# A change to a kernel

A Trainium2 kernel in raw Bass. Each change is traced through the code before it is run; then its result is given, and at the end why.

## The inputs

From the reference program:

~~~python
kernel_name = 'mk_macaron_d1_jaxref_r8_235b13'
~~~

The reference program's inputs, by name, type and shape:

~~~text
L0_attn_x: float32 [8, 512, 128]
L0_attn_Wq: float32 [128, 1024]
L0_attn_Wk: float32 [128, 1024]
L0_attn_Wv: float32 [128, 1024]
L0_attn_Wproj: float32 [1024, 128]
L0_attn_q_rms_w: float32 [64]
L0_attn_k_rms_w: float32 [64]
L0_attn_omega: float32 [16]
L0_attn_u: float32 [16, 64]
L0_ffn_W1: float32 [512, 128]
L0_ffn_b1: float32 [512]
L0_ffn_W2: float32 [128, 512]
L0_ffn_b2: float32 [128]
L0_ffn_scale: float32 []
~~~

## The kernel

This version passes the check below. Parts that the changes do not touch are left out, as marked.

~~~python
import math
from contextlib import ExitStack
import concourse.bass as bass
from concourse import mybir
ALU = mybir.AluOpType
ACT = mybir.ActivationFunctionType
AX = mybir.AxisListType
F32 = mybir.dt.float32
F16 = mybir.dt.float16
BF16 = mybir.dt.bfloat16
P = 128
LN_EPS = 1e-5
RMS_EPS = 1e-5
U_EPS = 1e-6
W_UP = 64.0
QKV_UP = 16.0
MASKED = -60000.0
EXP_SET = "natural_log_exp_and_others"
LAST, THIS, NEXT = -1, 0, 1
# ... lines 20 to 39 stand in the diff
     ("yt", 3, THIS), ("v", 0, 1, NEXT), ("gate", 0, NEXT), ("t", 0, NEXT), ("t", 1, NEXT)],
    [("s", 9, THIS), ("pl", 9, THIS), ("gr", 0, NEXT), ("pv", 8, THIS), ("t", 2, NEXT), ("t", 3, NEXT),
     ("h", "c", LAST), ("v", 0, 2, NEXT), ("v", 0, 3, NEXT)],
# ... lines 43 to 49 stand in the diff
     ("qk", 1, 3, NEXT), ("yt", 5, THIS), ("a", 6, NEXT), ("qkn", 1, 2, NEXT), ("qkn", 1, 3, NEXT)],
    [("s", 14, THIS), ("pl", 14, THIS), ("gl", 1, NEXT), ("pv", 13, THIS), ("a", 7, NEXT), ("gate", 1, NEXT)],
    [("s", 15, THIS), ("wp", 2, THIS), ("nm", 0, NEXT), ("yt", 6, THIS), ("pl", 15, THIS), ("t", 4, NEXT),
     ("t", 5, NEXT), ("pv", 14, THIS), ("t", 6, NEXT)],
]
BODY = sum(SLOTS, [])
PART = {
    "lead": [s for s in BODY if s[-1] == NEXT],
    "first": [s for s in BODY if s[-1] != LAST],
    "body": BODY,
    "final": [s for s in BODY if s[-1] != NEXT],
    "tail": [s for s in BODY if s[-1] == LAST],
}
# ... lines 63 to 73 stand in the diff
def macaron(nc: bass.Bass, x, Wq, Wk, Wv, Wproj, q_rms_w, k_rms_w, omega, u, W1, b1, W2, b2, scale, out):
    B, T, C = x.shape
    H, D = u.shape
    HD = H * D
    F = W1.shape[0]
    TB = T // P
    FB = F // P
# ... lines 81 to 86 stand in the diff
    assert units("body") % len(RING) == 0
    REGION = {0: (0, 512), 1: (512, 384), 3: (896, 128), 2: (1024, 256)}
    SCOLS = 1280
    SBANK = [((0,), 0, 512), ((1, 3), 512, 512), ((2,), 1024, 256)]
    with ExitStack() as ctx:
        def sb(name, shape, dt=F32):
            return ctx.enter_context(nc.sbuf_tensor(name, shape, dt))
        def sem(name):
            return ctx.enter_context(nc.semaphore(name))
        ps = ctx.enter_context(nc.psum_tensor("ps", [P, 8, 512], F32))
        Y_BANK = 3
        ident = sb("ident", [P, P])
        ident16 = sb("ident16", [P, P], F16)
        causal16 = sb("causal16", [P, P], F16)
# ... lines 101 to 107 stand in the diff
        wqkv_h = sb("wqkv_h", [P, 3 * HD], F16)
        wqkv_l = sb("wqkv_l", [P, 3 * HD], F16)
        wp_h = sb("wp_h", [P, NP, C], F16)
        wp_l = sb("wp_l", [P, NP, C], F16)
        wu = sb("wu", [P, H])
# ... lines 113 to 120 stand in the diff
        kw = sb("kw", [P, 1])
        qws = sb("qws", [P, 1])
        kws = sb("kws", [P, 1])
        om = sb("om", [P, H])
# ... lines 125 to 129 left out
        x_in = sb("x_in", [P, TB, C])
        x_1 = sb("x_1", [P, TB, C])
        x_att = sb("x_att", [P, TB, C])
        x_2 = sb("x_2", [P, TB, C])
        x_out = sb("x_out", [P, TB, C])
        NORMS = ("a", "att", "c")
        stats = {n: sb(f"stats_{n}", [P, TB, 6]) for n in NORMS}
        mv = {n: sb(f"mv_{n}", [P, TB, 2]) for n in NORMS}
        veps = {n: sb(f"veps_{n}", [P, TB]) for n in NORMS}
        lnv = {n: sb(f"lnv_{n}", [P, TB]) for n in NORMS}
        rstd = {n: sb(f"rstd_{n}", [P, TB]) for n in NORMS}
        z = {n: sb(f"z_{n}", [P, TB, C]) for n in ("a", "att")}
# ... lines 142 to 150 stand in the diff
        hid = sb("hid", [P, FB, T])
        hid_l = sb("hid_l", [P, FB, T], F16)
        sq = sb("sq", [P, 2, 2, 512])
        ss = sb("ss", [P, TB, 2 * HH])
        ssl = sb("ssl", [P, TB, 2 * HH])
        rs = sb("rs", [P, TB, 2 * HH])
        qkn = sb("qkn", [P, 2, HH // 2, TB * P])
        v_buf = sb("v_buf", [P, 2 * TB * H * (D + 1)], F16)
        v_hl = v_buf[:, :].rearrange("p (a t h n) -> p a t h n", a=2, t=TB, h=H)
        q1 = sb("q1", [P, H, T], F16)
        k1 = sb("k1", [P, H, T], F16)
        q2 = sb("q2", [P, H, T], F16)
        k2 = sb("k2", [P, H, T], F16)
# ... lines 164 to 169 left out
        gate = sb("gate", [P, TB, HH])
# ... lines 171 to 186 left out
        hid_h = hid[:, :, :].bitcast(BF16)[:, :, 1::2]
# ... lines 188 to 197 left out
        s_wffn = sem("s_wffn")
        s_wload = sem("s_wload")
        s_unit = sem("s_unit")
        s_const = sem("s_const")
        s_icol = sem("s_icol")
        s_rows16 = sem("s_rows16")
# ... lines 204 to 220 left out
        s_grow = sem("s_grow")
        s_mrow = sem("s_mrow")
        s_var = {n: sem(f"s_var_{n}") for n in NORMS}
        s_lnv = {n: sem(f"s_lnv_{n}") for n in NORMS}
# ... lines 225 to 230 stand in the diff
        s_sq = sem("s_sq")
        s_sqsum = sem("s_sqsum")
        s_ssl = sem("s_ssl")
        s_rs = sem("s_rs")
# ... lines 235 to 249 left out
        def row_of(a):
            return a.rearrange("(o n) -> o n", o=1)
        class Part:
            def __init__(self, part, before, rounds=0):
                self.part, self.before, self.rounds = part, before, rounds
# ... lines 255 to 261 stand in the diff
            def bank(self, stage, i=0):
                return ps[:, RING[self.unit(stage, i)[0]], :]
            def room(self, eng, stage, i=0):
                r, uses = self.unit(stage, i)
                if not (isinstance(uses, int) and uses == 0):
                    eng.wait_ge(work_taken[r], uses)
            def full(self, eng, stage, i=0):
                r, uses = self.unit(stage, i)
                eng.wait_ge(work_full[r], uses + 1)
            def taken(self, eng, stage, i=0, then=None):
                r, uses = self.unit(stage, i)
                if then is None or self.unit(then)[0] != r:
                    eng.wait_ge(work_taken[r], uses + 1)
            def filled_by(self, ins, stage, i=0):
                ins.then_inc(work_full[self.unit(stage, i)[0]], 1)
            def taken_by(self, ins, stage, i=0):
                ins.then_inc(work_taken[self.unit(stage, i)[0]], 1)
        def run(eng, do, at_part=None):
            def stages(part, b):
                for s in PART[part.part]:
                    if s[0] in do:
                        do[s[0]](part, s, b + s[-1], *s[1:-1])
            n = units("lead")
            stages(Part("lead", 0), -1)
            stages(Part("first", n), 0)
            n += units("first")
            if at_part:
                at_part("body")
            with eng.Fori(1, B - 1) as b:
                stages(Part("body", n, (b - 1) * (units("body") // len(RING))), b)
            if at_part:
                at_part("final")
            n += (B - 2) * units("body")
            stages(Part("final", n), B - 1)
            stages(Part("tail", n + units("final")), B)
        @block.sync
        def _(sp):
            sp.dma_start(w1ld, W1.rearrange("(a p) n -> p a n", p=P)).then_inc(s_wffn, 16)
# ... lines 300 to 306 stand in the diff
                sp.dma_start(ub, row_of(u.rearrange("h d -> (h d)")).broadcast_to([P, HD])).then_inc(s_wload, 16)
                sp.dma_start(kwb[:, :], row_of(k_rms_w).broadcast_to([P, D])).then_inc(s_wload, 16)
                for i, w in enumerate((Wq, Wk, Wv)):
                    sp.dma_start(wld[:, i * HD:(i + 1) * HD], w).then_inc(s_wload, 16)
                sp.dma_start(wpl, Wproj.rearrange("(a p) n -> p a n", p=P)).then_inc(s_wload, 16)
                for n in range(2):
                    sp.dma_start(qw[n * D:(n + 1) * D, :], q_rms_w.rearrange("(p o) -> p o", o=1)).then_inc(s_unit, 16)
                    sp.dma_start(kw[n * D:(n + 1) * D, :], k_rms_w.rearrange("(p o) -> p o", o=1)).then_inc(s_unit, 16)
                sp.wait_ge(s_rows16, 1)
                sp.dma_start(q1[GROW:GROW + 4, :, :], rows16[0:4, :].unsqueeze(1).broadcast_to([4, H, T])).then_inc(s_rows, 16)
                sp.wait_ge(s_zeros, 1)
                sp.dma_start(k1[MROW:MROW + 1, :, :], rows16[4:5, :].unsqueeze(1).broadcast_to([1, H, T])).then_inc(s_rows, 16)
            def load_x(part, s, b, n):
                if n == "a":
                    if not (isinstance(b, int) and b == 0):
# ... lines 322 to 327 stand in the diff
                        sp.dma_start(dst[:, hf * HH + n:(hf + 1) * HH:2, :],
                                     qkn16[n * D:(n + 1) * D, j, :, lo * T:(lo + 1) * T]).then_inc(done, 16)
                sp.wait_ge(s_hi, b * H + (hf + 1) * HH)
                place(q1[0:D, :, :], 0, 0, s_grow)
                place(k1[0:D, :, :], 1, 0, s_grow)
                part.taken(sp, ("gr", *s[1:]))
                for r in range(4):
                    sp.dma_start(k1[GROW + r:GROW + r + 1, hf * HH:(hf + 1) * HH, :],
# ... lines 336 to 338 left out
                part.taken(sp, ("t", 4 * hf + 3, s[-1]), 1)
                place(q2[D:P, :, :], 0, 1, s_dup)
                place(k2[0:D, :, :], 1, 1, s_dup)
            def max_rows(part, s, b, hf):
                part.taken(sp, s)
                sp.dma_start(q1[MROW:MROW + 1, hf * HH:(hf + 1) * HH, :], nmt[:, :]).then_inc(s_mrow, 16)
            def rows_and_parts(part, s, b, hf):
                gate_rows(part, ("gr", *s[1:]), b, hf)
# ... lines 347 to 357 stand in the diff
            g = nc.gpsimd
            g.memset(ident[:, :], 0.0).then_inc(s_const, 1)
# ... lines 360 to 366 stand in the diff
                   allow_small_or_imprecise_dtypes=True).then_inc(s_icol, 1)
            for t, n in ((rms_eps, RMS_EPS), (half, 0.5)):
                g.memset(t[:, :], n).then_inc(s_const, 1)
# ... lines 370 to 376 stand in the diff
            g.affine_select(out=causal16[:, :], in_=causal16[:, :], compare_op=ALU.is_ge, fill=MASKED, base=0,
# ... lines 378 to 388 stand in the diff
            def gate_weights(part, s, b):
                u3 = ub.rearrange("p (h n) -> p h n", h=H)
                uk3 = uk.rearrange("p (h n) -> p h n", h=H)
                k3 = wld[:, HD:2 * HD].rearrange("p (h n) -> p h n", h=H)
                pool.wait_ge(s_wload, 16 * 6)
                g.tensor_tensor(uk3, k3, u3, ALU.mult).then_inc(s_uk, 1)
                pool.wait_ge(s_uk, 1)
                g.tensor_tensor(uk3, uk3, kwb[:, :].unsqueeze(1).broadcast_to([P, H, D]), ALU.mult).then_inc(s_uk, 1)
# ... lines 397 to 399 left out
            def prepared(part, s, b):
                pool.wait_ge(s_prepared, 1)
            def exponentials_lo(part, s, b, h):
                n = b * H + h
                if not (isinstance(n, int) and n < 2):
                    pool.wait_ge(s_pv, n - 1)
                for j, (_, col, width) in enumerate(SBANK):
                    pool.wait_ge(s_exp, n * 3 + j + 1)
# ... lines 408 to 414 stand in the diff
            def hidden_lo(part, s, b, n):
                for r in range(FB):
                    part.taken(pool, s, r)
                    g.tensor_tensor(hid_l[:, r, :], hid[:, r, :], hid_h[:, r, :], ALU.subtract).then_inc(s_hid_l[n], 1)
            def over_rms(part, s, b, hf, t):
                pool.wait_ge(s_rs, (b * 2 + hf) * TB + t + 1)
                for j in range(2):
                    qk = qkn[:, j, :, t * P:(t + 1) * P].rearrange("p i (h n) -> p i h n", n=D)
                    r = rs[:, t, j * HH:(j + 1) * HH].rearrange("p (i h) -> p i h", h=2)
                    g.tensor_tensor(qk, qk, r.unsqueeze(3).broadcast_to([P, HH // 2, 2, D]), ALU.mult).then_inc(s_qkn, 1)
            run(pool, {"weights": gate_weights, "prepare": length_of_u, "prepared": prepared, "pl": exponentials_lo,
                       "qkn": over_rms, "m": weights_lo, "h": hidden_lo})
        @block.scalar
        def _(act):
# ... lines 429 to 433 left out
            a.activation(om_n[:, :], om_e[:, :], ACT.Ln, bias=1.0).then_inc(s_oml, 1)
            act.wait_ge(s_setup, 1)
            def attention_weights(part, s, b):
                act.wait_ge(s_wload, 16 * 6)
                a.activation(wqkv_h[:, :], wld, ACT.Copy, scale=QKV_UP).then_inc(s_whi, 1)
                a.activation(wp_h[:, :, :], wpl, ACT.Copy, scale=W_UP).then_inc(s_whi, 1)
# ... lines 440 to 451 stand in the diff
                    part.full(act, s, r)
# ... lines 453 to 462 stand in the diff
                    act.wait_ge(s_grow, g * 128)
                    act.wait_ge(s_dup, g * 128)
                blk = g * TB + t
                for j in range(2):
                    part.full(act, s, j)
                    if not (isinstance(blk, int) and blk < 2):
                        act.wait_ge(s_sqsum, (blk - 2) * 2 + j + 1)
                    a.activation(sq[:, t % 2, j, :], part.bank(s, j), ACT.Square).then_inc(s_sq, 1)
                    part.taken_by(a.activation(qkn[:, j, :, t * P:(t + 1) * P],
                                               part.bank(s, j).rearrange("p (i n) -> p i n", n=P), ACT.Copy), s, j)
            def inverse_rms(part, s, b, hf, t):
                blk = (b * 2 + hf) * TB + t
                act.wait_ge(s_sqsum, blk * 2 + 2)
                a.activation(ssl[:, t, :], ss[:, t, :], ACT.Ln, bias=rms_eps[:, :],
                             scale=1.0 / (D * QKV_UP * QKV_UP)).then_inc(s_ssl, 1)
                act.wait_ge(s_ssl, blk + 1)
                a.activation(rs[:, t, :], ssl[:, t, :], ACT.Exp, scale=-0.5).then_inc(s_rs, 1)
            def inverse_root(part, s, b, n):
# ... lines 481 to 483 left out
                a.activation(rstd[n][:, :], lnv[n][:, :], ACT.Exp, scale=-0.5).then_inc(s_rstd[n], 1)
            def gate_softplus(part, s, b, hf):
# ... lines 486 to 488 left out
                a.activation(lgl[:, :, :], lge[:, :, :], ACT.Ln, bias=1.0).then_inc(s_lgl, 1)
            def hi_parts(part, s, b, p):
                for j, w in enumerate((qws, kws)):
                    part.full(act, s, j)
                    a.activation(qkn16[:, j, p % 4, 0:T], part.bank(s, j), ACT.Identity, scale=w[:, :]).then_inc(s_hi, 1)
            def v_hi(part, s, b, j, t):
                part.full(act, s)
                a.activation(v_hl[:, 0, t, j * HH:(j + 1) * HH, 0:D], part.bank(s).rearrange("p (h n) -> p h n", n=D),
                             ACT.Copy).then_inc(s_v_h, 1)
            def exponentials(part, s, b, h):
                n = b * H + h
                if not (isinstance(n, int) and n < 2):
                    act.wait_ge(s_pv, n - 1)
                for j, (_, col, width) in enumerate(SBANK):
                    if not (isinstance(n, int) and n < 2):
                        act.wait_ge(s_pt_l, (n - 2) * 3 + j + 1)
                    act.wait_ge(s_s_ps, n * 3 + j + 1)
                    c = slice(col, col + width)
                    a.activation(pt[:, h % 2, c], ps[:, j, 0:width], ACT.Exp).then_inc(s_exp, 1)
            def y_hi(part, s, b, p):
# ... lines 509 to 520 stand in the diff
                pe.transpose(ps[:, 1, r * P:(r + 1) * P], w2ld[:, r * P:(r + 1) * P], ident[:, :]).then_inc(s_w12_ps, 1)
            pe.wait_ge(s_setup, 1)
            def prepared(part, s, b):
                pe.wait_ge(s_prepared, 1)
                pe.wait_ge(s_rows, 32)
            def product(dst, ah, al, bh, bl, first=True, last=True):
                pe.matmul(dst, ah, bh, start=first, stop=False)
                pe.matmul(dst, ah, bl, start=False, stop=False)
                return pe.matmul(dst, al, bh, start=False, stop=last)
            def turn(part, s, src):
                part.room(pe, s)
                for t in range(TB):
# ... lines 533 to 575 stand in the diff
                for j in range(2):
                    w = slice(j * HD + hf * 512, j * HD + hf * 512 + 512)
                    c = slice(t * P, (t + 1) * P)
                    part.room(pe, s, j)
                    part.filled_by(product(part.bank(s, j), zt_h["att"][:, c], zt_l["att"][:, c], wqkv_h[:, w],
                                           wqkv_l[:, w]), s, j)
            def project_v(part, s, b, j, t):
                w = slice(2 * HD + j * 512, 2 * HD + j * 512 + 512)
                c = slice(t * P, (t + 1) * P)
                part.room(pe, s)
                part.filled_by(product(part.bank(s), zt_h["att"][:, c], zt_l["att"][:, c], wqkv_h[:, w], wqkv_l[:, w]), s)
            def gate_logits(part, s, b, hf):
                w = slice(hf * HH, (hf + 1) * HH)
                part.room(pe, s)
                for t in range(TB):
                    c = slice(t * P, (t + 1) * P)
                    mm = product(part.bank(s)[:, t * HH:(t + 1) * HH], zt_h["att"][:, c], zt_l["att"][:, c], wu_h[:, w],
                                 wu_l[:, w])
                part.filled_by(mm, s)
            def gate_rows(part, s, b, hf):
                pe.wait_ge(s_gt, b * 2 + hf + 1)
                part.room(pe, s)
                for t in range(TB):
                    mm = pe.transpose(part.bank(s)[0:4 * HH, :].bitcast(F16)[:, t * P:(t + 1) * P],
                                      gt[:, t, :, :].rearrange("p r h -> p (r h)"), ident16[:, :])
                part.filled_by(mm, s)
            def turn_heads(part, s, b, p):
                pe.wait_ge(s_qkn, (b * 2 + p // 4 + 1) * TB * 2)
                for j in range(2):
                    part.room(pe, s, j)
                    for t in range(TB):
                        mm = pe.transpose(part.bank(s, j)[:, t * P:(t + 1) * P],
                                          qkn[:, j, p % 4, t * P:(t + 1) * P], ident[:, :])
                    part.filled_by(mm, s, j)
            def max_scores(part, s, b, h):
                pe.wait_ge(s_grow, (b * 2 + h // HH + 1) * 128)
                for i, blocks in enumerate(((3,), (2, 0), (1,))):
                    part.room(pe, s, i)
                    for ib in blocks:
                        keys = (ib + 1) * P
                        col = 384 if len(blocks) == 2 and ib == 0 else 0
                        dst = part.bank(s, i)[:, col:col + keys]
                        pe.matmul(dst, q1[0:MROW, h, ib * P:keys], k1[0:MROW, h, 0:keys], start=True, stop=False)
                        mm = pe.matmul(dst[:, ib * P:keys], ident16[:, :], causal16[:, :], start=False, stop=True)
                    part.filled_by(mm, s, i)
            def turn_max(part, s, b, hf):
                part.taken(pe, ("a", hf * HH + HH - 1, s[-1]), 2, then=s)
                part.room(pe, s)
                for t in range(TB):
                    mm = pe.transpose(part.bank(s)[0:HH, :].bitcast(F16)[:, t * P:(t + 1) * P],
                                      negm[:, t, hf * HH:(hf + 1) * HH], ident16[:, :])
                part.filled_by(mm, s)
            def scores(part, s, b, h):
# ... lines 629 to 632 left out
                for j, (blocks, first, _) in enumerate(SBANK):
                    if not (isinstance(n, int) and n == 0):
                        pe.wait_ge(s_exp, (n - 1) * 3 + j + 1)
                    for kb in blocks:
                        col, width = REGION[kb]
                        dst = ps[:, j, col - first:col - first + width]
# ... lines 639 to 641 left out
                        mm = pe.matmul(dst[:, 0:P], ident16[:, :], causal_t16[:, :], start=False, stop=True)
                    mm.then_inc(s_s_ps, 1)
            def weighted(part, s, b, h):
# ... lines 645 to 652 left out
                for ib in range(TB):
                    dst = ps[:, Y_BANK, ib * (D + 1):(ib + 1) * (D + 1)]
                    for kb in range(ib + 1):
                        col = REGION[kb][0] + (ib - kb) * P
                        c = slice(col, col + P)
                        mm = product(dst, pt_h[:, h % 2, c], pt_l[:, h % 2, c], v_hl[:, 0, kb, h, :], v_hl[:, 1, kb, h, :],
                                     kb == 0, kb == ib)
                mm.then_inc(s_pv, 1)
            def turn_y(part, s, b, p):
                pe.wait_ge(s_y, b * H + 2 * p + 2)
                turn(part, s, lambda t: ytok[:, p % 2, t, :])
            def project_out(part, s, b, i):
                part.taken(pe, ("yt", 2 * i + 1, s[-1]), then=s)
                part.room(pe, s)
                for t in range(TB):
                    c = slice(t * P, (t + 1) * P)
                    for n in range(2):
# ... lines 670 to 678 stand in the diff
        def _(dve):
            d = nc.vector
            steps = {"n": 0, "start": None}
            PER_ITERATION = 16
            def link(ins, rounds=0):
                steps["n"] += 1
                ins.then_inc(dve_step, 1)
                dve.wait_ge(dve_step, rounds * PER_ITERATION + steps["n"])
# ... lines 687 to 689 left out
                else:
                    assert steps["n"] - steps["start"] == PER_ITERATION, steps
                    steps["n"] = steps["start"] + (B - 2) * PER_ITERATION
# ... lines 693 to 702 stand in the diff
            dve.wait_ge(s_w12_ps, 2 * FB)
            d.tensor_scalar(w1s[:, :], ps[:, 0, :], W_UP, None, ALU.mult)
            d.tensor_scalar(w2s[:, :], ps[:, 1, :], W_UP, None, ALU.mult).then_inc(s_setup, 1)
            dve.wait_ge(s_setup, 1)
# ... lines 707 to 713 stand in the diff
                link(d.tensor_tensor(usq, ub, ub, ALU.mult))
                d.tensor_reduce(om_n[:, :], usq.rearrange("p (h n) -> p h n", h=H), AX.X, ALU.add).then_inc(s_usq, 1)
                dve.wait_ge(s_whi, 1)
                d.scalar_tensor_tensor(wqkv_l[:, :], wld, QKV_UP, wqkv_h[:, :], ALU.mult, ALU.subtract)
                dve.wait_ge(s_whi, 2)
                d.scalar_tensor_tensor(wp_l[:, :, :], wpl, W_UP, wp_h[:, :, :], ALU.mult, ALU.subtract)
                d.tensor_scalar(qws[:, :], qw[:, :], 1.0 / (math.sqrt(D) * QKV_UP), None, ALU.mult)
                d.tensor_scalar(kws[:, :], kw[:, :], 1.0 / QKV_UP, None, ALU.mult)
                dve.wait_ge(s_uk, 2)
                d.tensor_reduce(wu[:, :], uk.rearrange("p (h n) -> p h n", h=H), AX.X, ALU.add)
                dve.wait_ge(s_unorm, 1)
                link(d.tensor_scalar(un[:, :], un[:, :], U_EPS, None, ALU.max))
                link(d.reciprocal(un[:, :], un[:, :]))
                link(d.scalar_tensor_tensor(wu[:, :], wu[:, :], W_UP / math.sqrt(D), un[:, :], ALU.mult, ALU.mult))
                link(d.tensor_copy(wu_h[:, :], wu[:, :]))
# ... lines 729 to 732 left out
            def statistics(part, s, b, n):
                src = {"a": x_in, "att": x_1, "c": x_2}[n]
# ... lines 735 to 737 left out
                for t in range(TB):
                    ins = d.bn_stats(stats[n][:, t, :], src[:, t, :])
                link(ins, r)
                d.memset(veps[n][:, :], LN_EPS)
                for t in range(TB):
                    ins = d.bn_aggr(mv[n][:, t, :], stats[n][:, t, :])
                link(ins, r)
                d.tensor_tensor(veps[n][:, :], mv[n][:, :, 1], veps[n][:, :], ALU.add).then_inc(s_var[n], 1)
            def rounds(b, s):
                return 0 if isinstance(b, int) else b - s[-1] - 1
            def normalize(part, s, b, n):
                src = {"a": x_in, "att": x_1, "c": x_2}[n]
                dve.wait_ge(s_rstd[n], b + 1)
                for t in range(TB):
# ... lines 752 to 787 stand in the diff
                part.taken_by(d.scalar_tensor_tensor(dst[:, :, :].rearrange("p t c -> p (t c)"), part.bank(s),
                                                     1.0 / (W_UP * QKV_UP), src[:, :, :].rearrange("p t c -> p (t c)"),
                                                     ALU.mult, ALU.add), s)
                part.taken(dve, s)
            def square_sums(part, s, b, hf, t):
                blk = (b * 2 + hf) * TB + t
                for j in range(2):
                    dve.wait_ge(s_sq, blk * 2 + j + 1)
                    d.tensor_reduce(ss[:, t, j * HH:(j + 1) * HH], sq[:, t % 2, j, :].rearrange("p (h n) -> p h n", n=D), AX.X,
                                    ALU.add).then_inc(s_sqsum, 1)
            def take_logits(part, s, b, hf):
                r = rounds(b, s)
                part.full(dve, s)
# ... lines 801 to 806 left out
            def gates(part, s, b, hf):
# ... lines 808 to 817 left out
                d.tensor_tensor(gt[:, :, 3, :], jgate[:, :, :], gt[:, :, 2, :], ALU.subtract).then_inc(s_gt, 1)
# ... lines 819 to 830 left out
            def maxima(part, s, b, h):
                for i, blocks in enumerate(((3,), (2, 0), (1,))):
                    part.full(dve, s, i)
                    for ib in blocks:
                        col = 384 if len(blocks) == 2 and ib == 0 else 0
                        ins = d.tensor_reduce(negm[:, ib, h:h + 1], part.bank(s, i)[:, col:col + (ib + 1) * P], AX.X, ALU.max,
# ... lines 837 to 844 left out
            def over_sums(part, s, b, h):
# ... lines 846 to 850 left out
                d.tensor_tensor(ytok[:, (h // 2) % 2, :, (h % 2) * D:(h % 2 + 1) * D], y[:, :, 0:D],
                                rden[:, :].unsqueeze(2).broadcast_to([P, TB, D]), ALU.mult).then_inc(s_y, 1)
            def v_lo(part, s, b, j, t):
                part.full(dve, s)
                dve.wait_ge(s_v_h, (b * 2 + j) * TB + t + 1)
                hs = slice(j * HH, (j + 1) * HH)
                part.taken_by(d.tensor_tensor(v_hl[:, 1, t, hs, 0:D], part.bank(s).rearrange("p (h n) -> p h n", n=D),
                                              v_hl[:, 0, t, hs, 0:D], ALU.subtract), s)
            def y_lo(part, s, b, p):
# ... lines 860 to 868 stand in the diff
        "L0_attn_omega", "L0_attn_u", "L0_ffn_W1", "L0_ffn_b1", "L0_ffn_W2", "L0_ffn_b2", "L0_ffn_scale"]
def kernel(**inputs):
    import numpy as np
# ... lines 872 to 885 left out
~~~

## The check

Each version is built for the chip and then run in the instruction-level simulator with its race detector on. The run must end, and the outputs must be finite and agree with the reference within bounds. A version can fail by a data race, a semaphore race, a deadlock, NaN or inf, wrong values, a read of memory that it has not written, or a refusal by the build. The simulator fills memory that was never written with NaN and refuses most reads of bytes that still belong to an earlier tile. The race detector takes semaphore waits and drains, with what follows from them, as order. Queue order serves between TensorE's matmuls and transposes, except in the row-tile case below; on another engine it does not order a compute instruction's write after an earlier compute instruction's read, whatever the distance. It also counts as data races, when nothing orders them, two engines on one PSUM bank and 32-partition quadrant, reads included; two matmuls from different row tiles of one tiling mode into one bank and quadrant; and two Pool instructions in which different Q7 cores both read or both write the same 16 partitions, the cores being counted from each operand's start partition. A wait on an engine's compute instruction covers its earlier compute instructions. Most reads of SBUF or PSUM bytes last written under another tensor's name are refused, padding included.

## Change 1, to the kernel above

~~~diff
--- before.py
+++ after.py
@@ -20,20 +20,20 @@
 SLOTS = [
     [("s", 0, THIS), ("ln1", "a", NEXT), ("pl", 0, THIS), ("gr", 1, THIS), ("pv", 15, LAST), ("ln2", "a", NEXT),
      ("t", 7, THIS), ("v", 1, 0, THIS)],
-    [("s", 1, THIS), ("pl", 1, THIS), ("pv", 0, THIS), ("sel", "a", NEXT), ("v", 1, 1, THIS), ("v", 1, 2, THIS),
+    [("s", 1, THIS), ("pl", 1, THIS), ("pv", 0, THIS), ("zt", "a", NEXT), ("v", 1, 1, THIS), ("v", 1, 2, THIS),
      ("v", 1, 3, THIS)],
-    [("s", 2, THIS), ("pl", 2, THIS), ("rows", 1, THIS), ("m", "a", NEXT), ("pv", 1, THIS), ("zt", "a", NEXT),
+    [("s", 2, THIS), ("pl", 2, THIS), ("rows", 1, THIS), ("m", "a", NEXT), ("pv", 1, THIS),
      ("yt", 7, LAST)],
     [("s", 3, THIS), ("pl", 3, THIS), ("a", 8, THIS), ("pv", 2, THIS), ("a", 9, THIS), ("h", "a", NEXT),
      ("wp", 3, LAST)],
     [("s", 4, THIS), ("pl", 4, THIS), ("a", 10, THIS), ("pv", 3, THIS), ("out", "a", NEXT), ("ln1", "c", LAST),
      ("a", 11, THIS), ("yt", 0, THIS), ("yt", 1, THIS)],
-    [("s", 5, THIS), ("pl", 5, THIS), ("a", 12, THIS), ("wp", 0, THIS), ("back", "a", NEXT), ("pv", 4, THIS),
+    [("s", 5, THIS), ("pl", 5, THIS), ("a", 12, THIS), ("wp", 0, THIS), ("add", "a", NEXT), ("pv", 4, THIS),
      ("ln1", "att", NEXT), ("a", 13, THIS)],
     [("s", 6, THIS), ("pl", 6, THIS), ("ln2", "att", NEXT), ("a", 14, THIS), ("pv", 5, THIS),
      ("zt", "att", NEXT)],
     [("s", 7, THIS), ("pl", 7, THIS), ("a", 15, THIS), ("ln2", "c", LAST), ("qk", 0, 0, NEXT), ("nm", 1, THIS),
-     ("qk", 0, 1, NEXT), ("sel", "c", LAST), ("qkn", 0, 0, NEXT), ("qk", 0, 2, NEXT), ("pv", 6, THIS),
+     ("qk", 0, 1, NEXT), ("qkn", 0, 0, NEXT), ("qk", 0, 2, NEXT), ("pv", 6, THIS),
      ("qkn", 0, 1, NEXT), ("qk", 0, 3, NEXT), ("yt", 2, THIS), ("qkn", 0, 2, NEXT), ("zt", "c", LAST),
      ("qkn", 0, 3, NEXT)],
     [("s", 8, THIS), ("pl", 8, THIS), ("pv", 7, THIS), ("gl", 0, NEXT), ("m", "c", LAST), ("v", 0, 0, NEXT),
@@ -43,7 +43,7 @@
     [("s", 10, THIS), ("pl", 10, THIS), ("wp", 1, THIS), ("pv", 9, THIS), ("out", "c", LAST), ("rows", 0, NEXT),
      ("a", 0, NEXT)],
     [("s", 11, THIS), ("pl", 11, THIS), ("a", 1, NEXT), ("pv", 10, THIS), ("a", 2, NEXT)],
-    [("s", 12, THIS), ("pl", 12, THIS), ("a", 3, NEXT), ("qk", 1, 0, NEXT), ("back", "c", LAST),
+    [("s", 12, THIS), ("pl", 12, THIS), ("a", 3, NEXT), ("qk", 1, 0, NEXT), ("add", "c", LAST),
      ("qk", 1, 1, NEXT), ("yt", 4, THIS), ("pv", 11, THIS), ("qk", 1, 2, NEXT), ("qkn", 1, 0, NEXT),
      ("a", 4, NEXT)],
     [("s", 13, THIS), ("pl", 13, THIS), ("qkn", 1, 1, NEXT), ("pv", 12, THIS), ("a", 5, NEXT),
@@ -63,11 +63,14 @@
 PART["lead"].insert(PART["lead"].index(("m", "a", NEXT)), ("weights", NEXT))
 PART["lead"].insert(PART["lead"].index(("h", "a", NEXT)) + 1, ("prepare", NEXT))
 PART["lead"].insert(PART["lead"].index(("qk", 0, 0, NEXT)), ("prepared", NEXT))
-UNITS = {"zt": 2, "sel": 2, "m": 2, "h": 4, "out": 1, "back": 1, "qk": 2, "gl": 1, "gr": 1, "t": 2, "a": 3, "nm": 1, "v": 1,
-         "yt": 1, "wp": 1}
+UNITS = {"h": 4, "out": 1, "qk": 2, "gl": 1, "gr": 1, "t": 2, "a": 3, "nm": 1, "v": 1, "yt": 1, "wp": 1}
 RING = (4, 5, 6, 7)
+def units_of(s):
+    if s[0] == "zt":
+        return 2 if s[1] == "att" else 1
+    return UNITS.get(s[0], 0)
 def units(part):
-    return sum(UNITS.get(s[0], 0) for s in PART[part])
+    return sum(units_of(s) for s in PART[part])
 def slopes_of(heads):
     start = 2.0 ** (-2.0 ** (-(math.log2(heads) - 3)))
     return [start * start ** i for i in range(heads)]
@@ -81,6 +84,8 @@
     NP = H // 2
     HH = H // 2
     RPT = P // FB
+    LO_ROW = 32
+    FIRST = 1
     GROW = 64
     MROW = 96
     assert C == P and T == 512 and F == 512 and D == 64 and H == 16 and B >= 3
@@ -101,7 +106,6 @@
         causal_t16 = sb("causal_t16", [P, P], F16)
         rms_eps = sb("rms_eps", [P, 1])
         half = sb("half", [P, H])
-        sel = sb("sel", [P, 4, P])
         jcol = sb("jcol", [P, TB])
         w1s = sb("w1s", [P, F])
         w2s = sb("w2s", [P, F])
@@ -113,8 +117,10 @@
         wu_h = sb("wu_h", [P, H], F16)
         wu_l = sb("wu_l", [P, H], F16)
         b1c = sb("b1c", [P, FB])
-        b2c = sb("b2c", [P, 1])
-        b2half = sb("b2half", [P, 1])
+        b2ld = sb("b2ld", [LO_ROW + 1, C])
+        b2cut = sb("b2cut", [LO_ROW + 1, C], F16)
+        b2rows = sb("b2rows", [LO_ROW + 1, TB, C], F16)
+        ones = sb("ones", [LO_ROW + 1, P], F16)
         sc = sb("sc", [P, 1])
         sc_up = sb("sc_up", [P, 1])
         qw = sb("qw", [P, 1])
@@ -142,9 +148,8 @@
         zt_h = {n: sb(f"zt_h_{n}", [P, T], F16) for n in ("a", "att")}
         zt_l = {n: sb(f"zt_l_{n}", [P, T], F16) for n in ("a", "att")}
         z["c"], zt_h["c"], zt_l["c"] = z["a"], zt_h["a"], zt_l["a"]
-        o_ffn = sb("o_ffn", [P, T])
-        od = sb("od", [P, 2, P])
-        ev = sb("ev", [P, 2, F])
+        ev = {n: sb(f"ev_{n}", [P, 2 * FB, C]) for n in ("a", "c")}
+        od = sb("od", [P, 2 * FB])
         weff = sb("weff", [P, 2, F])
         w2_h = sb("w2_h", [P, F], F16)
         w_l = sb("w_l", [P, 2, F], F16)
@@ -225,6 +230,9 @@
         s_rstd = {n: sem(f"s_rstd_{n}") for n in NORMS}
         s_z = {n: sem(f"s_z_{n}") for n in NORMS}
         s_zt_h = {n: sem(f"s_zt_h_{n}") for n in NORMS}
+        s_ev = {n: sem(f"s_ev_{n}") for n in ("a", "c")}
+        s_od = {n: sem(f"s_od_{n}") for n in ("a", "c")}
+        s_weff = {n: sem(f"s_weff_{n}") for n in ("a", "c")}
         s_w2_h = {n: sem(f"s_w2_h_{n}") for n in ("a", "c")}
         s_w_l = {n: sem(f"s_w_l_{n}") for n in ("a", "c")}
         s_hid_l = {n: sem(f"s_hid_l_{n}") for n in ("a", "c")}
@@ -255,7 +263,7 @@
                 self.at, n = {}, 0
                 for s in PART[part]:
                     self.at[s] = n
-                    n += UNITS.get(s[0], 0)
+                    n += units_of(s)
             def unit(self, stage, i=0):
                 n = self.before + self.at[stage] + i
                 return n % len(RING), n // len(RING) + self.rounds
@@ -300,7 +308,8 @@
             sp.dma_start(w2ld, W2).then_inc(s_wffn, 16)
             sp.dma_start(b1c[:, :], b1.rearrange("(a p) -> p a", p=P),
                          allow_slow_non_contiguous=True).then_inc(s_wffn, 16)
-            sp.dma_start(b2c[:, :], b2.rearrange("(p o) -> p o", o=1)).then_inc(s_wffn, 16)
+            for row in (0, LO_ROW):
+                sp.dma_start(b2ld[row:row + 1, :], row_of(b2)).then_inc(s_wffn, 16)
             sp.dma_start(sc[:, :], row_of(scale).broadcast_to([P, 1])).then_inc(s_wffn, 16)
             sp.dma_start(om[:, :], row_of(omega).broadcast_to([P, H])).then_inc(s_wffn, 16)
             def load_weights(part, s, b):
@@ -322,6 +331,15 @@
                         sp.wait_ge(s_var["att"], b)
                     sp.dma_start(x_in[:, :, :], x[b].rearrange("(t p) c -> p t c", p=P) if isinstance(b, int) else
                                  x[bass.ds(b, 1)].rearrange("o (t p) c -> p (o t) c", p=P)).then_inc(s_x, 16)
+            def spread_even_tokens(part, s, b, n):
+                if n == "att":
+                    return
+                sp.wait_ge(s_z[n], b * TB + 1)
+                if not (isinstance(b, int) and b == 0):
+                    sp.wait_ge(s_weff[n], b * 2)
+                for r in range(2 * FB):
+                    row = FIRST + 2 * r
+                    sp.dma_start(ev[n][:, r, :], z[n][row:row + 1, 0, :].unsqueeze(1).broadcast_to([1, P, C])).then_inc(s_ev[n], 16)
             def place_operands(part, s, b, hf):
                 def place(dst, j, lo, done):
                     for n in range(2):
@@ -347,11 +365,11 @@
                 copy_parts(part, s, b, hf)
             def store(part, s, b, n):
                 if n == "c":
-                    part.taken(sp, s)
+                    part.taken(sp, ("out", *s[1:]))
                     sp.dma_start(out[b].rearrange("(t p) c -> p t c", p=P) if isinstance(b, int) else
                                  out[bass.ds(b, 1)].rearrange("o (t p) c -> p (o t) c", p=P),
                                  x_out[:, :, :]).then_inc(s_out, 16)
-            run(sp, {"weights": load_weights, "ln1": load_x, "rows": place_operands, "nm": max_rows, "back": store})
+            run(sp, {"weights": load_weights, "ln1": load_x, "ln2": spread_even_tokens, "rows": place_operands, "nm": max_rows, "add": store})
             sp.wait_ge(s_out, 16 * B)
         @block.gpsimd
         def _(pool):
@@ -360,7 +378,6 @@
             g.memset(ident16[:, :], 0.0).then_inc(s_const, 1)
             g.memset(causal16[:, :], 0.0).then_inc(s_const, 1)
             g.memset(causal_t16[:, :], 0.0).then_inc(s_const, 1)
-            g.memset(sel[:, :, :], 0.0).then_inc(s_const, 1)
             g.iota(jcol[:, :], [[P, TB]], base=-(T // 2), channel_multiplier=1,
                    allow_small_or_imprecise_dtypes=True).then_inc(s_const, 1)
             g.iota(icol, [[-1, T]], base=T // 2, channel_multiplier=0,
@@ -370,7 +387,7 @@
             for h, s in enumerate(slopes_of(H)):
                 last = g.memset(slopes[:, h:h + 1], s)
             last.then_inc(s_const, 1)
-            pool.wait_ge(s_const, 5)
+            pool.wait_ge(s_const, 4)
             for m in (ident, ident16):
                 g.affine_select(out=m[:, :], in_=m[:, :], compare_op=ALU.not_equal, fill=1.0, base=0,
                                 pattern=[[-1, P]], channel_multiplier=1).then_inc(s_const, 1)
@@ -378,11 +395,7 @@
                             pattern=[[-1, P]], channel_multiplier=1).then_inc(s_const, 1)
             g.affine_select(out=causal_t16[:, :], in_=causal_t16[:, :], compare_op=ALU.is_ge, fill=MASKED, base=0,
                             pattern=[[1, P]], channel_multiplier=-1).then_inc(s_const, 1)
-            for n, first in enumerate((2, 10, 1, 9)):
-                s = sel[:, n, :].rearrange("p (r e) -> p r e", r=FB)
-                g.affine_select(out=s, in_=s, compare_op=ALU.not_equal, fill=1.0, base=-first,
-                                pattern=[[-2, FB], [1000, RPT]], channel_multiplier=1).then_inc(s_const, 1)
-            pool.wait_ge(s_const, 17)
+            pool.wait_ge(s_const, 12)
             g.memset(k1[D:P, :, :], 0.0).then_inc(s_zeros, 1)
             pool.wait_ge(s_zeros, 1)
             pool.wait_ge(s_setup, 1)
@@ -408,7 +421,7 @@
                     c = slice(col, col + width)
                     g.tensor_tensor(pt_l[:, h % 2, c], pt[:, h % 2, c], pt_h[:, h % 2, c], ALU.subtract).then_inc(s_pt_l, 1)
             def weights_lo(part, s, b, n):
-                part.taken(pool, s, 0)
+                pool.wait_ge(s_weff[n], b * 2 + 1)
                 g.tensor_tensor(w_l[:, 0, :], weff[:, 0, :], w1_h, ALU.subtract).then_inc(s_w_l[n], 1)
                 pool.wait_ge(s_w2_h[n], b + 1)
                 g.tensor_tensor(w_l[:, 1, :], weff[:, 1, :], w2_h[:, :], ALU.subtract).then_inc(s_w_l[n], 1)
@@ -440,12 +453,13 @@
             def prepared(part, s, b):
                 act.wait_ge(s_prepared, 1)
             def zt_hi(part, s, b, n):
-                for i in range(2):
+                width = T // units_of(s)
+                for i in range(units_of(s)):
                     part.full(act, s, i)
-                    a.activation(zt_h[n][:, i * 2 * P:(i + 1) * 2 * P], part.bank(s, i)[:, 0:2 * P],
+                    a.activation(zt_h[n][:, i * width:(i + 1) * width], part.bank(s, i)[:, 0:width],
                                  ACT.Copy).then_inc(s_zt_h[n], 1)
             def w2_hi(part, s, b, n):
-                part.taken(act, s, 1)
+                act.wait_ge(s_weff[n], b * 2 + 2)
                 a.activation(w2_h[:, :], weff[:, 1, :], ACT.Copy).then_inc(s_w2_h[n], 1)
             def gelu(part, s, b, n):
                 for r in range(FB):
@@ -453,10 +467,6 @@
                     part.taken_by(a.activation(hid[:, r, :], part.bank(s, r), ACT.Gelu, bias=b1c[:, r:r + 1],
                                                scale=1.0 / W_UP), s, r)
                 act.preload_act_table_set(EXP_SET)
-            def ffn_out(part, s, b, n):
-                part.full(act, s)
-                part.taken_by(a.activation(o_ffn[:, :], part.bank(s), ACT.Identity, bias=b2half[:, :],
-                                           scale=0.5 / W_UP), s)
             def take_qk(part, s, b, hf, t):
                 g = b * 2 + hf
                 if t == 0 and not (isinstance(g, int) and g == 0):
@@ -509,12 +519,12 @@
                 part.full(act, s)
                 a.activation(y_h[:, p % 2, :], part.bank(s), ACT.Copy).then_inc(s_y_h, 1)
             run(act, {"weights": attention_weights, "prepared": prepared, "ln1": inverse_root, "qkn": inverse_rms, "zt":
-                      zt_hi, "m": w2_hi, "h": gelu, "out": ffn_out, "qk": take_qk, "gate": gate_softplus, "t": hi_parts,
+                      zt_hi, "m": w2_hi, "h": gelu, "qk": take_qk, "gate": gate_softplus, "t": hi_parts,
                       "v": v_hi, "s": exponentials, "yt": y_hi})
         @block.tensor
         def _(pe):
-            pe.wait_ge(s_const, 17)
-            pe.wait_ge(s_wffn, 16 * 6)
+            pe.wait_ge(s_const, 12)
+            pe.wait_ge(s_wffn, 16 * 7)
             for r in range(FB):
                 pe.transpose(ps[:, 0, r * P:(r + 1) * P], w1ld[:, r, :], ident[:, :]).then_inc(s_w12_ps, 1)
             for r in range(FB):
@@ -533,43 +543,31 @@
                     mm = pe.transpose(part.bank(s)[:, t * P:(t + 1) * P], src(t), ident[:, :])
                 part.filled_by(mm, s)
             def zt(part, s, b, n):
-                for i in range(2):
-                    pe.wait_ge(s_z[n], b * TB + 2 * i + 2)
+                blocks = TB // units_of(s)
+                for i in range(units_of(s)):
+                    pe.wait_ge(s_z[n], b * TB + (i + 1) * blocks)
                     part.room(pe, s, i)
-                    for t in range(2):
-                        mm = pe.transpose(part.bank(s, i)[:, t * P:(t + 1) * P], z[n][:, 2 * i + t, :], ident[:, :])
+                    for t in range(blocks):
+                        mm = pe.transpose(part.bank(s, i)[:, t * P:(t + 1) * P], z[n][:, blocks * i + t, :], ident[:, :])
                     part.filled_by(mm, s, i)
-            def adapter_vectors(part, s, b, n):
-                pe.wait_ge(s_z[n], b * TB + 1)
-                for i in range(2):
-                    part.room(pe, s, i)
-                    for f in range(2):
-                        mm = pe.matmul(part.bank(s, i)[:, f * P:(f + 1) * P], sel[:, 2 * i + f, :], z[n][:, 0, :],
-                                       start=True, stop=True)
-                    part.filled_by(mm, s, i)
-            def adapter_blocks(part, s, b, n):
-                for i in range(2):
-                    part.taken(pe, ("sel", *s[1:]), i, then=s)
-                for i in range(2):
-                    part.room(pe, s, i)
-                    part.filled_by(pe.matmul(part.bank(s, i), od[:, i, :], ev[:, i, :], start=True, stop=True), s, i)
             def hidden(part, s, b, n):
                 pe.wait_ge(s_w_l[n], (b + 1) * 2)
-                part.taken(pe, ("zt", *s[1:]), 1, then=s)
+                part.taken(pe, ("zt", *s[1:]), 0, then=s)
                 for r in range(FB):
                     c = slice(r * P, (r + 1) * P)
                     part.room(pe, s, r)
                     part.filled_by(product(part.bank(s, r), w1_h[:, c], w_l[:, 0, c], zt_h[n][:, :], zt_l[n][:, :]), s, r)
             def ffn_out(part, s, b, n):
                 part.room(pe, s)
+                pe.matmul(part.bank(s), ones[:, :], b2rows[:, :, :].rearrange("p t c -> p (t c)"), start=True, stop=False)
                 for r in range(FB):
                     pe.wait_ge(s_hid_l[n], b * FB + r + 1)
-                    c = slice(r * P, (r + 1) * P)
-                    mm = product(part.bank(s), w2_h[:, c], w_l[:, 1, c], hid_h[:, r, :], hid_l[:, r, :], r == 0, r == FB - 1)
+                    w = slice(r * P, (r + 1) * P)
+                    for t in range(TB):
+                        c = slice(t * P, (t + 1) * P)
+                        mm = product(part.bank(s)[:, c], hid_h[:, r, c], hid_l[:, r, c], w2_h[:, w], w_l[:, 1, w], False,
+                                     r == FB - 1)
                 part.filled_by(mm, s)
-            def ffn_back(part, s, b, n):
-                part.taken(pe, ("out", *s[1:]), then=s)
-                turn(part, s, lambda t: o_ffn[:, t * P:(t + 1) * P])
             def project_qk(part, s, b, hf, t):
                 if (hf, t) == (0, 0):
                     part.taken(pe, ("zt", "att", s[-1]), 1, then=s)
@@ -670,9 +668,7 @@
                         mm = product(part.bank(s)[:, c], y_h[:, n, c], y_l[:, n, c], wp_h[:, 2 * i + n, :],
                                      wp_l[:, 2 * i + n, :], n == 0, n == 1)
                 part.filled_by(mm, s)
-            run(pe, {"prepared": prepared, "zt": zt, "sel": adapter_vectors, "m": adapter_blocks, "h": hidden, "out":
-                     ffn_out, "back": ffn_back,
-                     "qk": project_qk, "v": project_v, "gl": gate_logits, "gr": gate_rows,
+            run(pe, {"prepared": prepared, "zt": zt, "h": hidden, "out": ffn_out, "qk": project_qk, "v": project_v, "gl": gate_logits, "gr": gate_rows,
                      "t": turn_heads, "a": max_scores, "nm": turn_max, "s": scores, "pv": weighted, "yt": turn_y,
                      "wp": project_out})
         @block.vector
@@ -693,10 +689,15 @@
             link(d.memset(rows16[0:5, :], 1.0))
             dve.wait_ge(s_icol, 1)
             d.tensor_copy(rows16[0:2, :], icol[0:2, :])
-            d.memset(ev[:, :, :], 0.0)
+            d.memset(ones[:, :], 1.0)
+            d.memset(b2rows[:, :, :], 0.0)
             d.memset(q1[D:P, :, :], 0.0).then_inc(s_rows16, 1)
-            dve.wait_ge(s_wffn, 16 * 6)
-            d.tensor_scalar(b2half[:, :], b2c[:, :], 0.5, None, ALU.mult)
+            dve.wait_ge(s_wffn, 16 * 7)
+            top, low = slice(0, 1), slice(LO_ROW, LO_ROW + 1)
+            d.tensor_scalar(b2rows[top, :, :], b2ld[top, :].unsqueeze(1).broadcast_to([1, TB, C]), W_UP, None, ALU.mult)
+            link(d.tensor_scalar(b2cut[low, :], b2ld[low, :], W_UP, None, ALU.mult))
+            d.scalar_tensor_tensor(b2rows[low, :, :], b2ld[low, :].unsqueeze(1).broadcast_to([1, TB, C]), W_UP,
+                                   b2cut[low, :].unsqueeze(1).broadcast_to([1, TB, C]), ALU.mult, ALU.subtract)
             d.tensor_scalar(sc_up[:, :], sc[:, :], W_UP, None, ALU.mult)
             link(d.tensor_scalar(om_e[:, :], om[:, :], -1.0, None, ALU.mult))
             d.tensor_tensor(om_n[:, :], om[:, :], om_e[:, :], ALU.min).then_inc(s_omn, 1)
@@ -707,7 +708,7 @@
             def attention_weights(part, s, b):
                 dve.wait_ge(s_oml, 2)
                 link(d.scalar_tensor_tensor(om[:, :], om[:, :], 0.0, om_n[:, :], ALU.max, ALU.add))
-                dve.wait_ge(s_const, 17)
+                dve.wait_ge(s_const, 12)
                 link(d.tensor_tensor(om[:, :], om[:, :], slopes[:, :], ALU.mult))
                 dve.wait_ge(s_wload, 16 * 6)
                 dve.wait_ge(s_unit, 64)
@@ -752,36 +753,37 @@
                     d.tensor_scalar(z[n][:, t, :], src[:, t, :], mv[n][:, t, 0:1], rstd[n][:, t:t + 1], ALU.subtract,
                                     ALU.mult).then_inc(s_z[n], 1)
             def zt_lo(part, s, b, n):
-                for i in range(2):
-                    c = slice(i * 2 * P, (i + 1) * 2 * P)
+                width = T // units_of(s)
+                for i in range(units_of(s)):
+                    c = slice(i * width, (i + 1) * width)
                     part.full(dve, s, i)
-                    dve.wait_ge(s_zt_h[n], b * 2 + i + 1)
-                    part.taken_by(d.tensor_tensor(zt_l[n][:, c], part.bank(s, i)[:, 0:2 * P], zt_h[n][:, c], ALU.subtract), s, i)
-            def adapter_factors(part, s, b, n):
-                part.full(dve, s, 0)
-                part.taken_by(d.tensor_copy(od[:, :, :].rearrange("p a n -> p (a n)"), part.bank(s, 0)[:, 0:2 * P]), s, 0)
-                part.full(dve, s, 1)
+                    if n != "att":
+                        odd = part.bank(s, i)[:, FIRST + 1:FIRST + 1 + 4 * FB].rearrange("p (r two) -> p r two", two=2)[:, :, 0]
+                        d.tensor_scalar(od[:, :], odd, sc_up[:, :], None, ALU.mult).then_inc(s_od[n], 1)
+                    dve.wait_ge(s_zt_h[n], b * units_of(s) + i + 1)
+                    part.taken_by(d.tensor_tensor(zt_l[n][:, c], part.bank(s, i)[:, 0:width], zt_h[n][:, c], ALU.subtract), s, i)
+            def adapted_weights(part, s, b, n):
+                dve.wait_ge(s_od[n], b + 1)
+                dve.wait_ge(s_ev[n], (b + 1) * 16 * 2 * FB)
                 for r in range(FB):
-                    rows = slice(r * RPT, (r + 1) * RPT)
-                    d.tensor_copy(ev[rows, 0, r * P:(r + 1) * P], part.bank(s, 1)[rows, 0:P])
-                    dst = ev[rows, 1, :].rearrange("p (k r q) -> p k r q", k=FB, r=FB)[:, :, r, :]
-                    ins = d.tensor_copy(dst, part.bank(s, 1)[rows, P:2 * P].rearrange("p (q k) -> p k q", k=FB))
-                part.taken_by(ins, s, 1)
-            def adapted_weights(part, s, b, n):
-                for i, w in enumerate((w1s, w2s)):
-                    part.full(dve, s, i)
-                    part.taken_by(d.scalar_tensor_tensor(weff[:, i, :], part.bank(s, i), sc_up[:, :], w[:, :], ALU.mult,
-                                                         ALU.add), s, i)
+                    c = slice(r * C, (r + 1) * C)
+                    ins = d.scalar_tensor_tensor(weff[:, 0, c], ev[n][:, r, :], od[:, r:r + 1], w1s[:, c], ALU.mult, ALU.add)
+                ins.then_inc(s_weff[n], 1)
+                for r in range(FB):
+                    def part_of(w):
+                        return w.rearrange("p (k r q) -> p k r q", k=FB, r=FB)[:, :, r, :]
+                    ins = d.scalar_tensor_tensor(part_of(weff[:, 1, :]), ev[n][:, FB + r, :].rearrange("p (q k) -> p k q", k=FB),
+                                                 od[:, FB + r:FB + r + 1], part_of(w2s[:, :]), ALU.mult, ALU.add)
+                ins.then_inc(s_weff[n], 1)
             def add_ffn(part, s, b, n):
                 src, dst = {"a": (x_in, x_1), "c": (x_2, x_out)}[n]
+                out = ("out", *s[1:])
                 if n == "c" and not (isinstance(b, int) and b == 0):
                     dve.wait_ge(s_out, 16 * b)
-                add(part, s, src, dst)
-            def add(part, s, src, dst):
-                part.full(dve, s)
-                part.taken_by(d.tensor_tensor(dst[:, :, :].rearrange("p t c -> p (t c)"), part.bank(s),
-                                              src[:, :, :].rearrange("p t c -> p (t c)"), ALU.add), s)
-                part.taken(dve, s)
+                part.full(dve, out)
+                part.taken_by(d.scalar_tensor_tensor(dst[:, :, :].rearrange("p t c -> p (t c)"), part.bank(out), 0.5 / W_UP,
+                                                     src[:, :, :].rearrange("p t c -> p (t c)"), ALU.mult, ALU.add), out)
+                part.taken(dve, out)
             def add_attention(part, s, b, i):
                 src, dst = x_1 if i == 0 else x_att, x_2 if i == NP // 2 - 1 else x_att
                 part.full(dve, s)
@@ -860,9 +862,8 @@
                 part.full(dve, s)
                 dve.wait_ge(s_y_h, b * NP + p + 1)
                 part.taken_by(d.tensor_tensor(y_l[:, p % 2, :], part.bank(s), y_h[:, p % 2, :], ALU.subtract), s)
-            run(dve, {"prepare": attention_weights, "ln1": statistics, "ln2": normalize, "zt": zt_lo, "sel":
-                      adapter_factors, "m": adapted_weights,
-                      "back": add_ffn, "wp": add_attention, "qk": square_sums,
+            run(dve, {"prepare": attention_weights, "ln1": statistics, "ln2": normalize, "zt": zt_lo,
+                      "m": adapted_weights, "add": add_ffn, "wp": add_attention, "qk": square_sums,
                       "gl": take_logits, "gate": gates, "gr": take_gate_rows, "t": lo_parts, "a": maxima,
                       "nm": take_max_rows, "pv": over_sums, "v": v_lo, "yt": y_lo}, at_part)
 _INS = ["L0_attn_x", "L0_attn_Wq", "L0_attn_Wk", "L0_attn_Wv", "L0_attn_Wproj", "L0_attn_q_rms_w", "L0_attn_k_rms_w",
~~~

### Trace

1. The hunks, in the diff's order.
- SLOTS: `sel` goes. `zt a` moves to slot 1. `back` becomes `add` at its old places.
- UNITS: `zt a/c` take 1 unit, `m`, `sel` and `add` take none, and `out` keeps 1. `units_of` is new.
- Constants and SBUF: LO_ROW and FIRST are new. `sel`, `b2c`, `b2half` and `o_ffn` go. `b2ld`, `b2cut`, `b2rows`, `ones`, per-norm `ev` and a small `od` arrive.
- Semaphores: `s_ev`, `s_od` and `s_weff` are new.
- SP: two b2 loads, `spread_even_tokens`, and the store keyed on `out`.
- Pool: no `sel`, the `s_const` waits are 4 and 12, and `weights_lo` waits on `s_weff`.
- ACT: `zt_hi` by width, `w2_hi` on `s_weff`, and `ffn_out` removed.
- PE: adapter matmuls and `ffn_back` removed. `ffn_out` writes token-major with a bias matmul.
- DVE: b2 setup, `od` in `zt_lo`, `adapted_weights` by multiply-add, and `add_ffn` reading `out`'s bank.

2. Constant counts. The DMAs on `s_wffn` are w1ld, w2ld, b1c, two b2ld, sc and om, which is 7, so `16 * 7` fits. The increments on `s_const` are four memsets, jcol, two small tiles and slopes, which is 8, plus four affine_selects, giving 12. The first four are exactly the memsets that the selects read.

3. Is the ring still whole? The body loses 2 units (`zt a`, `zt c`), 4 (`sel`), 4 (`m`) and 2 (`back`), 12 in all. Twelve is a multiple of 4, so `units("body") % len(RING) == 0` still holds.

4. Are the adapter values the same? The old selectors with first = 2, 10, 1, 9 gave left tokens 2,4,..,16 and right tokens 1,3,..,15. The new `odd` slice is columns 2:18 with every second one kept, giving 2,4,..,16 (8 columns, matching `od`). The DMA rows are `1 + 2r` for r = 0..7, giving 1..15. The second half keeps the `(q k)` to `(k q)` order against `(k r q)`. The products match, with `sc_up` folded into `od`.

5. Are the new `ev` transfers ordered? SP waits `s_z >= b*4+1`, then `s_weff[n] >= 2b` for later batches. DVE waits for `(b+1)*128`, which is 8 DMAs of 16, the full total issued so far. The later `normalize c`, which overwrites the shared z, follows `m a` on DVE, and that wait proves the DMA reads finished. Closed.

6. Is the new `ffn_out` arithmetic right? The bias matmul with K=33 starts the bank over all 512 columns and 128 partitions. Rows 0 and 32 carry the high and low parts of 64*b2, and the other rows of `b2rows` are zero. Each later product has start False and, on the chip, adds. `hid_h[:, r, c]` as the stationary operand gives [token, C], and `0.5 / W_UP` halves both the product and the bias. Values agree. PE is the only writer, and its operands start at partition 0.

7. The DVE setup: `d.memset(b2rows...)` is followed, with the q1 memset and a wait on `s_wffn` between, by a write of `b2rows[top]`. No DVE completion is waited on between these two writes. The Trainium skill's Vector page says that the drain does not make a same-engine read-after-write safe, but does not settle write after write. The stated detector rule names write after read only. This stays an open, weaker suspicion. The low row is written after a `link`, which covers the memset.

8. Who releases `out`'s bank now? Before, ACT's `ffn_out` released it at stage `out`, by `part.taken_by(a.activation(o_ffn...), s)`. Now only DVE's `add_ffn` releases it, at stage `add`, through `part.taken_by(..., out)`. The ring has four banks, so the fourth unit after `out` needs that release.

9. In lead the stages are only those with NEXT. `out a` is followed by `add a` before `ln1 att` and `zt att`, with no unit between. DVE reaches `add a` at once, so lead passes.

10. In first, b = 0, slot 4 gives `a 10`, `out a` NEXT, `a 11`, `yt 0`, `yt 1`, and slot 5 gives `a 12`, `wp 0`, `add a`. Call `out`'s unit k.
- `a 11` takes k+1, k+2 and k+3.
- `yt 0` takes k+4, the same bank as k, since `n % 4` repeats.
- `yt 1` takes k+5, `a 12` k+6..k+8 and `wp 0` k+9.

11. PE at `yt 0`: `turn` calls `part.room(pe, s)`, which waits `work_taken[r] >= uses`. If `out` has uses = q, then `yt 0` has uses = q+1, so `work_taken[r]` must be q+1. The first q increments belong to units before `out`, and the next one is `out`'s own. It comes from DVE's `add_ffn` for b = 1 only.

12. DVE between `out` and `add`: its dictionary has no `out`. It runs `maxima` for `a 11`, which can finish because k+1..k+3 need only older units. Next is `y_lo` for `yt 0`, whose first line is `part.full(dve, s)`, a wait for `work_full[r] >= q+2`. PE supplies that increment only after the room wait of step 11. DVE cannot reach `add a`, because its instructions are issued in program order.

13. Can anything break the cycle? ACT's `y_hi` only waits for the same full and increments `s_y_h`. SP and Pool never increment `work_taken` for `out`. `room` has no escape, as uses is not 0 here. PE waits for DVE's take, and DVE waits for PE's fill, on every schedule.

14. The other pair repeats it in the body: `out c` is k in slot 10, `a 0` takes k+1..k+3, and `a 1` begins at k+4, while `add c` stands in slot 12. DVE's `maxima` for `a 1` would wait on PE, and PE on `add c`. The kernel stops before this point.

15. Space: removed are 2048+8+2048+1024+4096 = 9224 bytes. Added are 512+256+1024+256+32+8192 = 10272. Growth is about 1 KiB, and the total cannot be formed from the printed lines.

16. Ranking. The certain fault is the circular wait between PE's `room` for `yt 0` and DVE's delayed `add a` in the first part. The memset and overwrite of `b2rows` comes earlier in time, but rests on an unsettled rule. The forecast is a hang.

Verdict before the run: it deadlocks (chance of passing: 3 in 100).

### Result

The version failed with a data race.

~~~text
RaceCondition: Single-core race (core 0)
WRITE(b2rows) without proper synchronization with prior op WRITE(b2rows) which is DVE instruction #4, but this WRITE is only synchronized with DVE instructions through #1.
Prior Instruction I-7394 : DVE Memset out=[dt.uint32@b2rows_set:[[256, 33], [1, 256]]] mode=Const constant=0 
Current Instruction I-7397 : DVE TensorScalarPtr wait:S[s_wffn]>=112 out=[dt.float16@b2rows_set:[[512, 1], [1, 512]]] in=[dt.float32@b2ld_set:[[128, 1], [0, 4], [1, 128]], 64] op0=AluOpType.mult reverse0=False op1=AluOpType.bypass reverse1=False apply_transpose=False is_tensor_scalar_addr=False is_scalar_tensor_tensor=False is_tensor_tensor_scan=False negate_second_output=False 
~~~

## Why change 1 failed

Another version passed the same check. Against the failing version (the hunks that bear on the fault; 3 others are left out):

~~~diff
--- before.py
+++ after.py
@@ -26,9 +26,10 @@
      ("yt", 7, LAST)],
     [("s", 3, THIS), ("pl", 3, THIS), ("a", 8, THIS), ("pv", 2, THIS), ("a", 9, THIS), ("h", "a", NEXT),
      ("wp", 3, LAST)],
-    [("s", 4, THIS), ("pl", 4, THIS), ("a", 10, THIS), ("pv", 3, THIS), ("out", "a", NEXT), ("ln1", "c", LAST),
+    [("s", 4, THIS), ("pl", 4, THIS), ("a", 10, THIS), ("pv", 3, THIS), ("ln1", "c", LAST),
      ("a", 11, THIS), ("yt", 0, THIS), ("yt", 1, THIS)],
-    [("s", 5, THIS), ("pl", 5, THIS), ("a", 12, THIS), ("wp", 0, THIS), ("add", "a", NEXT), ("pv", 4, THIS),
+    [("s", 5, THIS), ("pl", 5, THIS), ("a", 12, THIS), ("wp", 0, THIS), ("out", "a", NEXT), ("pv", 4, THIS),
+     ("add", "a", NEXT),
      ("ln1", "att", NEXT), ("a", 13, THIS)],
     [("s", 6, THIS), ("pl", 6, THIS), ("ln2", "att", NEXT), ("a", 14, THIS), ("pv", 5, THIS),
      ("zt", "att", NEXT)],
@@ -41,9 +42,9 @@
     [("s", 9, THIS), ("pl", 9, THIS), ("gr", 0, NEXT), ("pv", 8, THIS), ("t", 2, NEXT), ("t", 3, NEXT),
      ("h", "c", LAST), ("v", 0, 2, NEXT), ("v", 0, 3, NEXT)],
     [("s", 10, THIS), ("pl", 10, THIS), ("wp", 1, THIS), ("pv", 9, THIS), ("out", "c", LAST), ("rows", 0, NEXT),
-     ("a", 0, NEXT)],
+     ("a", 0, NEXT), ("add", "c", LAST)],
     [("s", 11, THIS), ("pl", 11, THIS), ("a", 1, NEXT), ("pv", 10, THIS), ("a", 2, NEXT)],
-    [("s", 12, THIS), ("pl", 12, THIS), ("a", 3, NEXT), ("qk", 1, 0, NEXT), ("add", "c", LAST),
+    [("s", 12, THIS), ("pl", 12, THIS), ("a", 3, NEXT), ("qk", 1, 0, NEXT),
      ("qk", 1, 1, NEXT), ("yt", 4, THIS), ("pv", 11, THIS), ("qk", 1, 2, NEXT), ("qkn", 1, 0, NEXT),
      ("a", 4, NEXT)],
     [("s", 13, THIS), ("pl", 13, THIS), ("qkn", 1, 1, NEXT), ("pv", 12, THIS), ("a", 5, NEXT),
@@ -693,6 +692,7 @@
             d.memset(b2rows[:, :, :], 0.0)
             d.memset(q1[D:P, :, :], 0.0).then_inc(s_rows16, 1)
             dve.wait_ge(s_wffn, 16 * 7)
+            dve.wait_ge(s_rows16, 1)
             top, low = slice(0, 1), slice(LO_ROW, LO_ROW + 1)
             d.tensor_scalar(b2rows[top, :, :], b2ld[top, :].unsqueeze(1).broadcast_to([1, TB, C]), W_UP, None, ALU.mult)
             link(d.tensor_scalar(b2cut[low, :], b2ld[low, :], W_UP, None, ALU.mult))
~~~

The message names two writes of `b2rows`. The earlier is `d.memset(b2rows[:, :, :], 0.0)`, shown as `[[256, 33], [1, 256]]` of uint32. The later is the `top` write `d.tensor_scalar(b2rows[top, :, :], ...)`, 512 float16 on one partition.

After the linked `rows16` memset (DVE #1) come the `rows16` copy (#2), `ones` (#3), `b2rows` (#4) and `q1` (#5). The only wait between #4 and the `top` write is `dve.wait_ge(s_wffn, 16 * 7)`, which counts DMAs. DVE order is therefore known only "through #1". The deciding rule is the checker's: waits and drains give order, and queue order serves only between TensorE instructions.

The repair adds `dve.wait_ge(s_rows16, 1)`. The `q1` memset raises that semaphore, and a wait on it covers the earlier #4. This is real completion order, so it cures the fault.

Harm on a chip is not settled. The Trainium skill's Vector page measures stale reads after same-engine writes, and says one intervening DVE op removes them. The `q1` memset does intervene, so damage seems unlikely, but the page does not state write after write (not run).

The trace in hindsight. Step 7 found the exact pair and noted that no DVE completion is waited on. It then left it as a "weaker suspicion" because "the stated detector rule names write after read only". That narrows the rule: queue order was granted to TensorE alone, and only waits or drains count elsewhere. The setup lines alone showed the failure, before any ring stage runs.

Step 16 therefore ranked the faults wrongly. The hang in steps 8 to 14 follows from the printed slot order (not run). The passing version lacks it: no ring unit stands between `out a` and `add a`, and only the three units of `a 0` stand between `out c` and `add c`.

No step visited the bank sharing in `zt_lo`. There `d.tensor_scalar(od[:, :], odd, ...)` follows only `part.full`, while ACT's `zt_hi` reads the same bank after the same `full`. Those two engines' reads are unordered, which the check counts as a data race (not run).

To carry over. When a change adds a memset followed by a partial overwrite on DVE, look between the two for an explicit drain or a wait on a semaphore raised by that memset or a later DVE compute instruction. A wait on DMA loads whose issuer had not waited for the memset does not order the two writes for the checker.
